# A change to a kernel

A Trainium2 kernel in raw Bass. Each change is traced through the code before it is run; then its result is given, and at the end why.

## The inputs

From the reference program:

~~~python
kernel_name = 'mk_adj_preln_d4_adj_r2_e1b605'
~~~

The reference program's inputs, by name, type and shape:

~~~text
x: float32 [128, 128, 128]
adj: float32 [128, 128]
L0_gnn_Wg0: float32 [128, 128]
L0_gnn_bg0: float32 [128]
L0_gnn_Wg1: float32 [128, 128]
L0_gnn_bg1: float32 [128]
L0_gnn_Wih: float32 [4, 512, 128]
L0_gnn_Whh: float32 [4, 512, 128]
L0_gnn_bih: float32 [4, 512]
L0_gnn_bhh: float32 [4, 512]
L1_gnn_Wqkv: float32 [128, 384]
L1_gnn_Wo: float32 [128, 128]
L2_gnn_W: float32 [3, 128, 128]
L2_gnn_bias: float32 [128]
L3_gnn_W_lin: float32 [128, 128]
L3_gnn_W_val: float32 [128, 128]
L3_gnn_a: float32 [4, 32]
L3_gnn_W_out: float32 [128, 128]
L3_gnn_src: int32 [256]
L3_gnn_dst: int32 [256]
~~~

## The kernel

This version passes the check below. Parts that the changes do not touch are left out, as marked.

~~~python
from contextlib import ExitStack
import concourse.bass as bass
from concourse import mybir
F32 = mybir.dt.float32
F32R = mybir.dt.float32r
I32 = mybir.dt.int32
ALU = mybir.AluOpType
ACT = mybir.ActivationFunctionType
AXX = mybir.AxisListType.X
P = 128
EPS = 1e-5
LOG_EPS = 1e-8
NEG = -1e30
CUT = -3e38
SLOPE = 0.2
I, F, G, O = range(4)
def sync_names(nc, ctx, names):
    return {n: ctx.enter_context(nc.semaphore(n)) for n in names.split()}
def four_layers(nc, x_in, adj, adjT, Wg0, bg0, Wg1, bg1, WihT, WhhT, bihT, bhhT, WqkvT, Wo, W2, bias2,
                WlvT, a_col, WoutT, src_row, src_col, dst_row, dst_col, out):
    B = x_in.shape[0]
    T = C = P
    SKIPS = WihT.shape[1] // (4 * P)
    HEADS = a_col.shape[1]
    DH = C // HEADS
    E = src_row.shape[1]
    EC = E // P
    NB = 16
    TURNS = B // NB
    with ExitStack() as ctx:
        def sb(name, shape, dt=F32):
            return ctx.enter_context(nc.sbuf_tensor(name, shape, dt))
        passed = ctx.enter_context(nc.semaphore("passed"))
        def wait_apart(eng, sem, value):
            eng.wait_ge(sem, value)
            eng.sem_inc(passed, 1)
        def scope():
            stack = ctx.enter_context(ExitStack())
            return stack, lambda name, shape, dt=F32: stack.enter_context(nc.sbuf_tensor(name, shape, dt))
        x = sb("x", [P, B, C])
        ps = ctx.enter_context(nc.psum_tensor("ps", [P, 8, 512], F32))
# ... lines 42 to 46 left out
        b_lstm = sb("b_lstm", [P, SKIPS * 4])
        adjT_sb = sb("adjT_sb", [P, P])
        m_qk = sb("m_qk", [P, P])
        w_vo = sb("w_vo", [P, P])
        adj_causal = sb("adj_causal", [P, P])
        adj_ul = sb("adj_ul", [P, 2, P])
        diag_bc = sb("diag_bc", [P, P])
        w2_sb = sb("w2_sb", [P, 3, P])
        bias2_bc = sb("bias2_bc", [P, P])
        lv_hi = sb("lv_hi", [P, 2 * P], F32R)
        lv_lo = sb("lv_lo", [P, 2 * P], F32R)
        w_out = sb("w_out", [P, P])
        a_blk = sb("a_blk", [P, HEADS])
        iota_p = sb("iota_p", [P, EC])
        hot_s = sb("hot_s", [P, E])
        hot_d = sb("hot_d", [P, E], F32R)
        hot_sd = sb("hot_sd", [P, E], F32R)
        hot_sT = sb("hot_sT", [P, EC, P])
        hot_dT = sb("hot_dT", [P, EC, P])
        same = sb("same", [P, EC, E])
        cut_f = sb("cut_f", [P, E])
        cut_b = sb("cut_b", [P, E])
        log_a = sb("log_a", [P, EC])
        half = sb("half", [P, NB])
        stats = sb("stats", [P, NB, 6])
        mv = sb("mv", [P, NB, 2])
        rstd = sb("rstd", [P, NB])
        shift = sb("shift", [P, NB])
        hn = sb("hn", [P, NB, C])
        def norm_stats(b0, k, n, done, slot=0):
            for j in range(k, k + n):
                nc.vector.bn_stats(stats[:, slot + j],
                                   x[:, bass.ds(b0 + j, 1), :].rearrange("p a c -> p (a c)")).then_inc(done, 1)
        def norm_aggr(k, n, done):
            for j in range(k, k + n):
                nc.vector.bn_aggr(mv[:, j], stats[:, j]).then_inc(done, 1)
        def norm_apply(b0, k, n, done, slot=0):
            for j in range(k, k + n):
                nc.vector.tensor_scalar(hn[:, slot + j], x[:, bass.ds(b0 + j, 1), :].rearrange("p a c -> p (a c)"),
                                        mv[:, slot + j, 0:1], rstd[:, slot + j:slot + j + 1], ALU.subtract,
                                        ALU.mult).then_inc(done, 1)
        GB = NB // 2
        A = [sync_names(nc, ctx, " ".join(f"{n}{g}" for n in
                                          "a_stats a_aggr a_var a_rstd a_nmean a_shift a_hn a_axp a_ax a_w0p a_w0 a_up a_u a_Hp a_H a_gatep "
                                          "a_gate a_Hlo a_part a_cell a_tanh a_hid a_h32 a_lo a_lo_end a_outp a_out".split()))
             for g in range(2)]
        def sa(g, name):
            return A[g][f"{name}{g}"]
        def turn_start(i):
            return 0 if isinstance(i, int) and i == TURNS else i * NB
        def make_rstd(pool, i, g):
            wait_apart(pool, sa(g, "a_aggr"), i * GB + GB)
            r = rstd[:, g * GB:(g + 1) * GB]
            nc.gpsimd.tensor_scalar(r, mv[:, g * GB:(g + 1) * GB, 1], EPS, None, ALU.add).then_inc(sa(g, "a_var"), 1)
            pool.wait_ge(sa(g, "a_var"), i + 1)
            nc.gpsimd.tensor_tensor(r, r, half[:, 0:GB], ALU.pow).then_inc(sa(g, "a_rstd"), 1)
            sh = shift[:, g * GB:(g + 1) * GB]
            nc.gpsimd.tensor_scalar(sh, mv[:, g * GB:(g + 1) * GB, 0], -1.0, None, ALU.mult).then_inc(
                sa(g, "a_nmean"), 1)
            pool.wait_ge(sa(g, "a_rstd"), i + 1)
            pool.wait_ge(sa(g, "a_nmean"), i + 1)
            nc.gpsimd.tensor_tensor(sh, sh, r, ALU.mult).then_inc(sa(g, "a_shift"), 1)
        def relu_norm(act, i, g, k, n):
            if k == 0:
                act.wait_ge(sa(g, "a_shift"), i + 1)
            for j in range(g * GB + k, g * GB + k + n):
                nc.scalar.activation(hn[:, j], x[:, bass.ds(turn_start(i) + j, 1), :].rearrange("p a c -> p (a c)"),
                                     ACT.Relu, bias=shift[:, j:j + 1], scale=rstd[:, j:j + 1]).then_inc(
                                         sa(g, "a_hn"), 1)
        part0, tmp0 = scope()
        w_hi = tmp0("w_hi", [P, 2, SKIPS, 4, P], F32R)
        w_lo = tmp0("w_lo", [P, 2, SKIPS, 4, P], F32R)
        part, tmp = scope()
        w_raw = tmp("w_raw", [P, 2, SKIPS * 4 * P])
        w_lv = tmp("w_lv", [P, 2 * P])
        b0_col = tmp("b0_col", [P, 1])
        b1_bc = tmp("b1_bc", [P, P])
        b0_part = tmp("b0_part", [P, P])
        b_ih = tmp("b_ih", [P, SKIPS * 4])
        b_hh = tmp("b_hh", [P, SKIPS * 4])
        adj_sb = tmp("adj_sb", [P, P])
        wqkvT = tmp("wqkvT", [P, 3, P])
        wo_sb = tmp("wo_sb", [P, P])
        adj_diag = tmp("adj_diag", [P, P])
        a_sb = tmp("a_sb", [P, HEADS])
        iota_e = tmp("iota_e", [P, E])
        ends_row = tmp("ends_row", [P, 2, E], I32)
        ends_rowf = tmp("ends_rowf", [P, 2, E])
# ... lines 135 to 145 left out
        S = sync_names(nc, ctx, "ld_e ld_x0 ld_lstm ld_w ld_x1 ld_x pool_made dve_made w_high w_low pool_link dve_link "
                                "act_link pe_srt pe_w pe_b0 pe_adj")
        with nc.Block() as block:
# ... lines 149 to 174 left out
                def link(ins):
                    n[0] += 1
                    ins.then_inc(S["pool_link"], 1)
                    pool.wait_ge(S["pool_link"], n[0])
# ... lines 179 to 207 left out
            def _(dve):
                n = [0]
                def link(ins):
                    n[0] += 1
                    ins.then_inc(S["dve_link"], 1)
                    dve.wait_ge(S["dve_link"], n[0])
# ... lines 214 to 231 left out
                for g in range(2):
                    wait_apart(dve, sa(g, "a_stats"), GB)
                    norm_aggr(g * GB, GB, sa(g, "a_aggr"))
                dve.wait_ge(S["pe_srt"], 1)
# ... lines 236 to 271 left out
            def _(act):
                for g in range(2):
                    relu_norm(act, 0, g, 0, GB)
                act.wait_ge(S["ld_lstm"], n_lstm)
                for k in range(2):
                    nc.scalar.activation(hi_all[k], w_all[k], ACT.Copy).then_inc(S["w_high"], 1)
                act.wait_ge(S["ld_w"], n_w)
                nc.scalar.activation(lv_hi[:], w_lv[:], ACT.Copy).then_inc(S["w_high"], 1)
                act.wait_ge(S["dve_made"], 4)
                act.wait_ge(S["pool_made"], 2)
                nc.scalar.activation(log_a[:], rank[:], ACT.Ln).then_inc(S["act_link"], 1)
# ... lines 283 to 292 left out
                                               ends_colf[:, c], start=(c == 0), stop=(c == EC - 1))
                ins.then_inc(S["pe_srt"], 1)
                pe.wait_ge(S["ld_w"], n_w)
                pe.wait_ge(S["pool_made"], 2)
                nc.tensor.matmul(ps[:, 2, 0:P], ones[:], adj_diag[:], start=True, stop=True)
                nc.tensor.matmul(ps[:, 5, 0:P], ones[:], adjT_sb[:], start=True, stop=True)
                nc.tensor.matmul(ps[:, 3, 0:P], wqkvT[:, 0], wqkvT[:, 1], start=True, stop=True)
                nc.tensor.matmul(ps[:, 3, P:2 * P], wqkvT[:, 2], wo_sb[:], start=True, stop=True).then_inc(
                    S["pe_w"], 1)
                pe.wait_ge(S["dve_made"], 2)
                for c in range(EC):
                    ins = nc.tensor.matmul(ps[:, 4, c * P:(c + 1) * P], hot_s[:, c * P:(c + 1) * P], adj_sb[:],
                                           start=True, stop=True)
                ins.then_inc(S["pe_adj"], 1)
                pe.wait_ge(S["dve_made"], 3)
                nc.tensor.matmul(ps[:, 6, 0:P], b0_part[:], w_g[:, 1], start=True, stop=True).then_inc(S["pe_b0"], 1)
        part.close()
        CH = GB * T // 512
        CB = 512 // T
        hT = tmp0("hT", [P, 2, GB, T])
        u = tmp0("u", [P, 2, GB, C])
        H = tmp0("H", [P, 2, GB, T])
        H_hi = tmp0("H_hi", [P, 2, GB, T], F32R)
        H_lo = tmp0("H_lo", [P, 2, GB, T], F32R)
        hid_hi = tmp0("hid_hi", [P, 2, 512], F32R)
        hid_lo = tmp0("hid_lo", [P, 2, 512], F32R)
        gate = tmp0("gate", [P, 2, 4, 512])
        cell = tmp0("cell", [P, 2, 512])
        hid = tmp0("hid", [P, 2, 512])
        tanh_c = tmp0("tanh_c", [P, 2, 512])
        steps = []
        for p in range(1, SKIPS + 1):
            nb = min(GB, 512 // (T // p))
            for b0 in range(0, GB, nb):
                steps += [(p, j, j == p - 1, b0, nb, T // p) for j in range(p)]
        NS = len(steps)
        gates_of = [(I, G, O) if st[1] == 0 else (I, G, F, O) for st in steps]
        gates_before = [sum(len(z) for z in gates_of[:k]) for k in range(NS + 1)]
        parts_before = [sum(2 for st in steps[:k] if st[1] > 0) for k in range(NS + 1)]
        TG, TP = gates_before[NS], parts_before[NS]
        A0, OUT, W0, U1, A1, STEP = range(6)
        ITEMS = STEP + NS
        STATS_AT = {U1: (0, 3), A1: (3, 3), STEP: (6, 2)}
        AGGR_AT = STEP + 1
        APPLY_AT = {STEP + 3: (0, 1), STEP + 4: (1, 2), STEP + 5: (3, 2), STEP + 6: (5, 1), STEP + 8: (6, 1),
                    STEP + 9: (7, 1)}
        def interleave(engine, parts):
            def turn(i, first, last):
                for n in range(ITEMS):
                    for do, g, behind in parts:
                        if n >= behind:
                            do(i, g, n - behind, not last, not first)
                        elif not first:
                            do(i - 1, g, n - behind + ITEMS, True, True)
            turn(0, True, False)
            with engine.Fori(1, TURNS - 1) as i:
                turn(i, False, False)
            turn(TURNS - 1, False, True)
            for n in range(OUT + 1 + max(behind for _, _, behind in parts)):
                for do, g, behind in parts:
                    if n < behind:
                        do(TURNS - 1, g, n - behind + ITEMS, False, True)
                    elif n - behind == OUT:
                        do(TURNS, g, OUT, False, True)
        def gate_bank(g, k, m):
            return ps[:, 4 * g + (gates_before[k] + m) % 4]
        def at(buf, p, j, b0, nb, w):
            return buf[:, b0:b0 + nb, j:j + p * (w - 1) + 1:p]
        apart = [k > 0 and steps[k][0] == steps[k - 1][0] and steps[k][1] == 0 for k in range(NS)]
        inner = [not st[2] or apart[k + 1] for k, st in enumerate(steps[:-1])]
        def lo_sem(g, k):
            return sa(g, "a_lo" if inner[k] else "a_lo_end")
        def lo_count(i, k):
            kinds = [z == inner[k] for z in inner]
            return i * sum(kinds) + sum(kinds[:k + 1])
        def flat(buf, nb, w):
            return buf[:, 0:nb * w].rearrange("p (b w) -> p b w", b=nb)
        def hidden(k, g):
            p, j, last, b0, nb, w = steps[k]
            if last:
                return [at(h[:, g], p, j, b0, nb, w) for h in (H, H_hi, H_lo)]
            return [flat(h[:, g], nb, w) for h in (hid, hid_hi, hid_lo)]
        ld_x1, ld_x = (S["ld_x1"], 16), (S["ld_x"], 16 * (TURNS - 2))
        with nc.Block() as block:
            @block.gpsimd
            def _(pool):
                def item(i, g, n, more, _):
                    k = n - STEP
                    if 0 <= k < NS - 1 and inner[k]:
                        h32, h_hi, h_lo = hidden(k, g)
                        pool.wait_ge(sa(g, "a_h32"), i * (NS - 1) + k + 1)
                        nc.gpsimd.tensor_tensor(h_lo, h32, h_hi.bitcast(F32), ALU.subtract).then_inc(
                            sa(g, "a_lo"), 1)
                    if n == AGGR_AT:
                        make_rstd(pool, i + 1, g)
                interleave(pool, [(item, 0, 0), (item, 1, 1)])
            @block.vector
            def _(dve):
                def norm_piece(i, g, n):
                    if n in STATS_AT:
                        if (g, n) == (0, min(STATS_AT)):
                            dve.wait_ge(*(ld_x1 if isinstance(i, int) and i == 1 else ld_x))
                        norm_stats(turn_start(i) + g * GB, *STATS_AT[n], sa(g, "a_stats"), g * GB)
                    elif n == AGGR_AT:
                        wait_apart(dve, sa(g, "a_stats"), i * GB + GB)
                        norm_aggr(g * GB, GB, sa(g, "a_aggr"))
                def item(i, g, n, more, before):
                    if n == W0:
                        for c in range(CH):
                            dve.wait_ge(sa(g, "a_w0p"), i * CH + c + 1)
                            nc.vector.tensor_tensor(
                                hT[:, g, c * CB:(c + 1) * CB], ps[:, 4 * g + 2 + c].rearrange("p (b t) -> p b t", b=CB),
                                cut0[:].unsqueeze(1).to_broadcast([P, CB, T]), ALU.max).then_inc(sa(g, "a_w0"), 1)
                    elif n == U1:
                        for c in range(CH):
                            dve.wait_ge(sa(g, "a_up"), i * CH + c + 1)
                            nc.vector.tensor_tensor(
                                u[:, g, c * CB:(c + 1) * CB], ps[:, 4 * g + 2 + c].rearrange("p (b c) -> p b c", b=CB),
                                add1[:].unsqueeze(1).to_broadcast([P, CB, C]), ALU.add).then_inc(sa(g, "a_u"), 1)
                        norm_piece(i + 1, g, n)
                    elif n == A1:
                        for c in range(CH):
                            dve.wait_ge(sa(g, "a_H"), i * CH + c + 1)
                            nc.vector.scalar_tensor_tensor(
                                H_lo[:, g, c * CB:(c + 1) * CB].rearrange("p b t -> p (b t)"), ps[:, 4 * g + c], 0.0,
                                H_hi[:, g, c * CB:(c + 1) * CB].rearrange("p b t -> p (b t)").bitcast(F32),
                                ALU.max, ALU.subtract).then_inc(sa(g, "a_Hlo"), 1)
                        norm_piece(i + 1, g, n)
                    elif n == OUT and before:
                        for c in range(CH):
                            dve.wait_ge(sa(g, "a_outp"), i * CH - CH + c + 1)
                            xs = x[:, bass.ds(i * NB - NB + g * GB + c * CB, CB), :]
                            nc.vector.tensor_tensor(xs, xs, ps[:, 4 * g + 2 + c].rearrange("p (b c) -> p b c", b=CB),
                                                    ALU.add).then_inc(sa(g, "a_out"), 1)
                    elif n >= STEP:
                        k = n - STEP
# ... lines 429 to 431 left out
                        cc = flat(cell[:, g], nb, w)
                        dve.wait_ge(sa(g, "a_gate"), n0 + 2)
                        if j == 0:
                            nc.vector.tensor_tensor(cc, gi, gg, ALU.mult).then_inc(sa(g, "a_cell"), 1)
                        else:
                            nc.vector.tensor_tensor(gi, gi, gg, ALU.mult).then_inc(sa(g, "a_part"), 1)
                            dve.wait_ge(sa(g, "a_gate"), n0 + 3)
                            nc.vector.tensor_tensor(cc, cc, gf, ALU.mult).then_inc(sa(g, "a_part"), 1)
                            dve.wait_ge(sa(g, "a_part"), i * TP + parts_before[k] + 2)
                            nc.vector.tensor_tensor(cc, cc, gi, ALU.add).then_inc(sa(g, "a_cell"), 1)
                        norm_piece(i + 1, g, n)
                        h32, h_hi, _lo = hidden(k, g)
                        tc = flat(tanh_c[:, g], nb, w)
                        dve.wait_ge(sa(g, "a_tanh"), i * NS + k + 1)
                        if k < NS - 1:
                            nc.vector.tensor_tensor(h_hi, go, tc, ALU.mult).then_inc(sa(g, "a_hid"), 1)
                            nc.vector.tensor_tensor(h32, go, tc, ALU.mult).then_inc(sa(g, "a_h32"), 1)
                            if not inner[k]:
                                dve.wait_ge(sa(g, "a_h32"), i * (NS - 1) + k + 1)
                                nc.vector.tensor_tensor(_lo, h32, h_hi.bitcast(F32), ALU.subtract).then_inc(
                                    sa(g, "a_lo_end"), 1)
                        else:
                            nc.vector.tensor_tensor(h32, go, tc, ALU.mult).then_inc(sa(g, "a_hid"), 1)
                interleave(dve, [(item, 0, 0), (item, 1, 1)])
            @block.scalar
            def _(act):
# ... lines 458 to 470 left out
                def gates(i, g, n, *_):
                    k = n - STEP
                    if k >= 0:
                        p, j, last, b0, nb, w = steps[k]
                        for m, z in enumerate(gates_of[k]):
                            act.wait_ge(sa(g, "a_gatep"), i * TG + gates_before[k] + m + 1)
                            if apart[k] and z == O:
                                act.wait_ge(sa(g, "a_h32"), i * (NS - 1) + k)
                            nc.scalar.activation(gate[:, g, z, 0:nb * w], gate_bank(g, k, m)[:, 0:nb * w],
                                                 ACT.Tanh if z == G else ACT.Sigmoid,
                                                 bias=b_lstm[:, 4 * (p - 1) + z:4 * (p - 1) + z + 1]).then_inc(
                                                     sa(g, "a_gate"), 1)
                def cell_tanh(i, g, n, more, _):
                    k = n - STEP
                    if k >= 0:
                        nb, w = steps[k][4:]
                        act.wait_ge(sa(g, "a_cell"), i * NS + k + 1)
                        nc.scalar.activation(tanh_c[:, g, 0:nb * w], cell[:, g, 0:nb * w],
                                             ACT.Tanh).then_inc(sa(g, "a_tanh"), 1)
                        if n in APPLY_AT:
                            relu_norm(act, i + 1, g, *APPLY_AT[n])
# ... lines 492 to 494 left out
            def _(pe):
                def term(g, k, m, z, src, v_hi, v_lo, start, stop, half):
                    p, _, _, _, nb, w = steps[k]
                    dst = gate_bank(g, k, m)[:, 0:nb * w]
                    if half == 0:
                        nc.tensor.matmul(dst, w_hi[:, src, p - 1, z], v_hi, start=start, stop=False)
                        return nc.tensor.matmul(dst, w_lo[:, src, p - 1, z], v_hi, start=False, stop=False)
                    return nc.tensor.matmul(dst, w_hi[:, src, p - 1, z], v_lo, start=False, stop=stop)
                def input_share(i, g, n, *_):
                    k = n - STEP
                    if k >= 0 and steps[k][1] > 0:
                        p, j, _, b0, nb, w = steps[k]
                        for m, z in enumerate(gates_of[k]):
                            pe.wait_ge(sa(g, "a_gate"), i * TG + gates_before[k] + m - 3)
                            for part in (0, 1):
                                term(g, k, m, z, 0, at(H_hi[:, g], p, j, b0, nb, w), at(H_lo[:, g], p, j, b0, nb, w),
                                     True, False, part)
                def step(i, g, k):
                    p, j, last, b0, nb, w = steps[k]
                    gates = list(enumerate(gates_of[k]))
                    if k == 0:
                        pe.wait_ge(sa(g, "a_Hlo"), i * CH + CH)
                    if j == 0:
                        v = (at(H_hi[:, g], p, j, b0, nb, w), at(H_lo[:, g], p, j, b0, nb, w))
# ... lines 519 to 522 left out
                    if k > 0 and not apart[k]:
                        pe.wait_ge(sa(g, "a_hid"), i * NS + k)
                    for m, z in gates[:2]:
                        if apart[k] and gates_before[k] + m >= 4:
                            pe.wait_ge(sa(g, "a_gate"), i * TG + gates_before[k] + m - 3)
                        term(g, k, m, z, src, *v, j == 0, True, 0)
                    if k > 0 and not apart[k]:
# ... lines 530 to 532 left out
                    for m, z in gates[:2]:
                        term(g, k, m, z, src, *v, j == 0, True, 1).then_inc(sa(g, "a_gatep"), 1)
                    for m, z in gates[2:]:
                        if apart[k]:
                            pe.wait_ge(sa(g, "a_gate"), i * TG + gates_before[k] + m - 3)
                        term(g, k, m, z, src, *v, j == 0, True, 0)
                        term(g, k, m, z, src, *v, j == 0, True, 1).then_inc(sa(g, "a_gatep"), 1)
                def item(i, g, n, more, before):
                    if n == A0:
                        if before:
                            pe.wait_ge(sa(g, "a_gate"), i * TG)
                        for c in range(CH):
                            pe.wait_ge(sa(g, "a_hn"), i * GB + (c + 1) * CB)
                            for b in range(CB):
                                ins = nc.tensor.matmul(ps[:, 4 * g + c, b * T:(b + 1) * T],
                                                       hn[:, g * GB + c * CB + b], adjT_sb[:], start=True, stop=True)
                            ins.then_inc(sa(g, "a_axp"), 1)
                    elif n == OUT:
                        if before:
                            pe.wait_ge(sa(g, "a_hid"), i * NS)
                            for c in range(CH):
                                for b in range(CB):
                                    ins = nc.tensor.transpose(ps[:, 4 * g + 2 + c, b * T:(b + 1) * T],
                                                              H[:, g, c * CB + b], ident[:])
                                ins.then_inc(sa(g, "a_outp"), 1)
                    elif n == W0:
                        for c in range(CH):
                            pe.wait_ge(sa(g, "a_ax"), i * CH + c + 1)
                            if before:
                                pe.wait_ge(sa(g, "a_out"), i * CH - CH + c + 1)
                            nc.tensor.matmul(ps[:, 4 * g + 2 + c], w_g[:, 0],
                                             u[:, g, c * CB:(c + 1) * CB].rearrange("p b t -> p (b t)"),
                                             start=True, stop=True).then_inc(sa(g, "a_w0p"), 1)
                    elif n == U1:
                        for c in range(CH):
                            pe.wait_ge(sa(g, "a_w0"), i * CH + c + 1)
                            for b in range(CB):
                                ins = nc.tensor.matmul(ps[:, 4 * g + 2 + c, b * C:(b + 1) * C],
                                                       hT[:, g, c * CB + b], w_g[:, 1], start=True, stop=True)
                            ins.then_inc(sa(g, "a_up"), 1)
                    elif n == A1:
                        for c in range(CH):
                            pe.wait_ge(sa(g, "a_u"), i * CH + c + 1)
                            for b in range(CB):
                                ins = nc.tensor.matmul(ps[:, 4 * g + c, b * T:(b + 1) * T], u[:, g, c * CB + b],
                                                       adjT_sb[:], start=True, stop=True)
                            ins.then_inc(sa(g, "a_Hp"), 1)
                    else:
                        step(i, g, n - STEP)
                interleave(pe, [(input_share, 0, 0), (input_share, 1, 1), (item, 0, 0), (item, 1, 1)])
        part0.close()
        part, tmp = scope()
        W1 = 4
        QB = NB // W1
        hT1 = tmp("hT1", [P, W1, QB, T])
        hmT = tmp("hmT", [P, W1, QB, T])
        val = tmp("val", [P, W1, QB, C])
        prob = tmp("prob", [P, W1, QB, T])
        probT = tmp("probT", [P, W1, QB, T])
        nmax = tmp("nmax", [P, NB])
        rsum = tmp("rsum", [P, NB])
        rinv = tmp("rinv", [P, NB])
        S = sync_names(nc, ctx, "b_stats b_aggr b_var b_rstd b_hn b_hTp b_hT b_qp b_q b_vp b_v b_sp b_s b_max b_e b_pTp "
                                "b_pT b_op b_inv b_o")
        HT, PT, QK, VAL, SCORE, OUT1, EXP, STATS, APPLY = range(9)
        BESIDE = [(HT, 0), (PT, 2), (QK, 0), (VAL, 0), (EXP, 1), (SCORE, 0), (STATS, 0), (OUT1, 2), (APPLY, 1)]
        def pipeline(engine, stage):
            def turn(i, first, last):
                for step in range(W1):
                    for what, behind in BESIDE:
                        g = step - behind
                        if g >= 0:
                            stage(i, what, g, not last, not first)
                        elif not first:
                            stage(i - 1, what, g + W1, True, True)
            turn(0, True, False)
            with engine.Fori(1, TURNS - 1) as i:
                turn(i, False, False)
            turn(TURNS - 1, False, True)
            for step in range(max(behind for _, behind in BESIDE)):
                for what, behind in BESIDE:
                    if behind > step:
                        stage(TURNS - 1, what, step - behind + W1, False, True)
        BANK = {HT: (0, 0), QK: (1, 1), VAL: (2, 2), PT: (3, 3), SCORE: (4, 5), OUT1: (6, 7)}
        def bank(what, g):
            return ps[:, BANK[what][g % 2]]
        def by4(ap, n=QB):
            return ap.rearrange("p (b t) -> p b t", b=n)
        def group_rstd(pool, s, count, g):
            r = rstd[:, g * QB:(g + 1) * QB]
            wait_apart(pool, s["aggr"], count * QB + QB)
            nc.gpsimd.tensor_scalar(r, mv[:, g * QB:(g + 1) * QB, 1], EPS, None, ALU.add).then_inc(s["var"], 1)
            pool.wait_ge(s["var"], count + 1)
            nc.gpsimd.tensor_tensor(r, r, half[:, 0:QB], ALU.pow).then_inc(s["rstd"], 1)
        NORM = {n: S["b_" + n] for n in ("stats", "aggr", "var", "rstd")}
        with nc.Block() as block:
            @block.gpsimd
            def _(pool):
                def stage(i, what, g, more, before):
                    if what == STATS:
                        group_rstd(pool, NORM, i * W1 + g, g)
                pipeline(pool, stage)
            @block.vector
            def _(dve):
                def stage(i, what, g, more, before):
                    count = i * W1 + g + 1
                    if what == SCORE:
                        dve.wait_ge(S["b_sp"], count)
                        nc.vector.tensor_tensor(prob[:, g], by4(bank(SCORE, g)),
                                                adj_causal[:].unsqueeze(1).to_broadcast([P, QB, T]),
                                                ALU.add).then_inc(S["b_s"], 1)
                        dve.wait_ge(S["b_s"], count)
                        nc.vector.tensor_reduce(nmax[:, g * QB:(g + 1) * QB], prob[:, g], AXX, ALU.max,
                                                negate=True).then_inc(S["b_max"], 1)
                    elif what == STATS:
                        norm_stats(turn_start(i + 1), g * QB, QB, S["b_stats"])
                        wait_apart(dve, S["b_stats"], i * NB + (g + 1) * QB)
                        norm_aggr(g * QB, QB, S["b_aggr"])
                    elif what == OUT1:
                        dve.wait_ge(S["b_e"], count)
                        nc.vector.reciprocal(rinv[:, g * QB:(g + 1) * QB], rsum[:, g * QB:(g + 1) * QB]).then_inc(
                            S["b_inv"], 1)
                        dve.wait_ge(S["b_op"], count)
                        dve.wait_ge(S["b_inv"], count)
                        for b in range(QB):
                            xs = x[:, bass.ds(i * NB + g * QB + b, 1), :].rearrange("p a c -> p (a c)")
                            ins = nc.vector.scalar_tensor_tensor(xs, bank(OUT1, g)[:, b * C:(b + 1) * C],
                                                                 rinv[:, g * QB + b:g * QB + b + 1], xs,
                                                                 ALU.mult, ALU.add)
                        ins.then_inc(S["b_o"], 1)
                    elif what == APPLY:
                        dve.wait_ge(S["b_hTp"], count)
                        dve.wait_ge(S["b_rstd"], count)
                        norm_apply(turn_start(i + 1), g * QB, QB, S["b_hn"])
                pipeline(dve, stage)
            @block.scalar
            def _(act):
                def copy(sem, count, dst, src, done, func=ACT.Copy):
                    act.wait_ge(sem, count)
                    nc.scalar.activation(dst, by4(src), func).then_inc(done, 1)
                def stage(i, what, g, more, before):
# ... lines 674 to 680 left out
                    elif what == EXP:
                        act.wait_ge(S["b_max"], count)
                        for b in range(QB):
                            n = g * QB + b
                            ins = nc.scalar.activation(prob[:, g, b], prob[:, g, b], ACT.Exp, bias=nmax[:, n:n + 1],
                                                       accum_out=rsum[:, n:n + 1])
                        ins.then_inc(S["b_e"], 1)
                    elif what == PT:
                        copy(S["b_pTp"], count, probT[:, g], bank(PT, g), S["b_pT"])
                pipeline(act, stage)
            @block.tensor
            def _(pe):
                def four(dst, product, done):
                    for b in range(QB):
                        ins = product(dst[:, b * T:(b + 1) * T], b)
                    ins.then_inc(done, 1)
                def stage(i, what, g, more, before):
                    count = i * W1 + g + 1
                    if what == HT:
                        if before:
                            pe.wait_ge(S["b_hn"], (count - W1) * QB)
                        four(bank(HT, g), lambda dst, b: nc.tensor.transpose(dst, hn[:, g * QB + b], ident[:]),
                             S["b_hTp"])
                    elif what == QK:
                        pe.wait_ge(S["b_hT"], count)
                        nc.tensor.matmul(bank(QK, g), m_qk[:], hT1[:, g].rearrange("p b t -> p (b t)"),
                                         start=True, stop=True).then_inc(S["b_qp"], 1)
                    elif what == VAL:
                        if before or g > 0:
                            pe.wait_ge(S["b_v"], count - 1)
                        four(bank(VAL, g), lambda dst, b: nc.tensor.matmul(dst, hT1[:, g, b], w_vo[:],
                                                                           start=True, stop=True), S["b_vp"])
                    elif what == SCORE:
                        pe.wait_ge(S["b_q"], count)
                        if before or g > 1:
                            pe.wait_ge(S["b_s"], count - 2)
                        four(bank(SCORE, g), lambda dst, b: nc.tensor.matmul(dst, hmT[:, g, b], hT1[:, g, b],
                                                                             start=True, stop=True), S["b_sp"])
# ... lines 719 to 722 left out
                    elif what == OUT1:
                        pe.wait_ge(S["b_pT"], count)
                        pe.wait_ge(S["b_v"], count)
                        if before or g > 1:
                            pe.wait_ge(S["b_o"], count - 2)
                        four(bank(OUT1, g), lambda dst, b: nc.tensor.matmul(dst, probT[:, g, b], val[:, g, b],
                                                                            start=True, stop=True), S["b_op"])
# ... lines 730 to 736 left out
        S = sync_names(nc, ctx, "c_stats c_aggr c_var c_rstd c_hn c_hr c_xb c_zp c_z0 c_z12 c_op c_o")
        NORM2 = {n: S["c_" + n] for n in ("stats", "aggr", "var", "rstd")}
        def one_behind(engine, spread, gather):
            def turn(i, first, last):
                for g in range(W1):
                    spread(i, g, not last, not first)
                    if g > 0:
                        gather(i, g - 1, not last, not first)
                    elif not first:
                        gather(i - 1, W1 - 1, True, True)
# ... lines 747 to 754 left out
                def relu(i, g):
                    if not (isinstance(i, int) and i == 0):
                        wait_apart(pool, S["c_hn"], (i * W1 - W1 + g + 1) * QB)
                    nc.gpsimd.tensor_scalar(hr[:, g * QB:(g + 1) * QB], hn[:, g * QB:(g + 1) * QB], 0.0, None,
                                            ALU.max).then_inc(S["c_hr"], 1)
                def spread(i, g, more, before):
                    if before:
                        pool.wait_ge(S["c_o"], i * W1 - W1 + g + 1)
                    nc.gpsimd.tensor_tensor(xb[:, g * QB:(g + 1) * QB], x[:, bass.ds(i * NB + g * QB, QB), :],
                                            bias2_bc[:].unsqueeze(1).to_broadcast([P, QB, C]),
                                            ALU.add).then_inc(S["c_xb"], 1)
                    if more:
                        group_rstd(pool, NORM2, i * W1 + g, g)
                def gather(i, g, more, before):
                    if more:
                        relu(i + 1, g)
# ... lines 771 to 775 left out
                def spread(i, g, more, before):
                    dve.wait_ge(S["c_zp"], i * W1 + g + 1)
                    nc.vector.scalar_tensor_tensor(z0[:, g], by4(ps[:, 4 * (g % 2)]), 0.0,
                                                   diag_bc[:].unsqueeze(1).to_broadcast([P, QB, T]),
                                                   ALU.max, ALU.mult).then_inc(S["c_z0"], 1)
                    if more:
                        norm_stats((i + 1) * NB, g * QB, QB, S["c_stats"])
                def gather(i, g, more, before):
                    dve.wait_ge(S["c_xb"], i * W1 + g + 1)
                    dve.wait_ge(S["c_op"], i * W1 + g + 1)
                    nc.vector.tensor_tensor(x[:, bass.ds(i * NB + g * QB, QB), :], by4(ps[:, 4 * (g % 2) + 3]),
                                            xb[:, g * QB:(g + 1) * QB], ALU.add).then_inc(S["c_o"], 1)
                    if more:
                        dve.wait_ge(S["c_rstd"], i * W1 + g + 1)
                        norm_apply((i + 1) * NB, g * QB, QB, S["c_hn"])
                def aggr(i, g, more, before):
                    if more:
                        wait_apart(dve, S["c_stats"], i * NB + (g + 1) * QB)
                        norm_aggr(g * QB, QB, S["c_aggr"])
                def spread_and_aggr(i, g, more, before):
                    spread(i, g, more, before)
                    aggr(i, g, more, before)
                one_behind(dve, spread_and_aggr, gather)
            @block.scalar
            def _(act):
                with act.Fori(0, TURNS) as i:
                    for g in range(W1):
                        act.wait_ge(S["c_zp"], i * W1 + g + 1)
                        nc.scalar.activation(z12[:, g].rearrange("p b k t -> p (b k t)").rearrange(
                            "p (a n) -> p a n", a=2), ps[:, 4 * (g % 2) + 1:4 * (g % 2) + 3],
                                             ACT.Copy).then_inc(S["c_z12"], 1)
            @block.tensor
            def _(pe):
                def spread(i, g, more, before):
                    k = 4 * (g % 2)
                    pe.wait_ge(S["c_hr"], i * W1 + g + 1)
                    if before or g > 1:
                        pe.wait_ge(S["c_z0"], i * W1 + g - 1)
                        pe.wait_ge(S["c_z12"], i * W1 + g - 1)
                    for b in range(QB):
                        nc.tensor.transpose(ps[:, k, b * T:(b + 1) * T], hn[:, g * QB + b], ident[:])
                    for b in range(QB):
                        ins = nc.tensor.matmul(ps[:, k + 1 + b // 2, (b % 2) * 2 * T:(b % 2 + 1) * 2 * T],
                                               hr[:, g * QB + b], adj_ul[:].rearrange("p k t -> p (k t)"),
                                               start=True, stop=True)
                    ins.then_inc(S["c_zp"], 1)
                def gather(i, g, more, before):
                    k = 4 * (g % 2)
                    pe.wait_ge(S["c_z0"], i * W1 + g + 1)
                    pe.wait_ge(S["c_z12"], i * W1 + g + 1)
                    if before or g > 1:
                        pe.wait_ge(S["c_o"], i * W1 + g - 1)
                    for b in range(QB):
                        dst = ps[:, k + 3, b * C:(b + 1) * C]
                        nc.tensor.matmul(dst, z0[:, g, b], w2_sb[:, 0], start=True, stop=False)
                        nc.tensor.matmul(dst, z12[:, g, b, 0], w2_sb[:, 1], start=False, stop=False)
                        ins = nc.tensor.matmul(dst, z12[:, g, b, 1], w2_sb[:, 2], start=False, stop=True)
                    ins.then_inc(S["c_op"], 1)
                one_behind(pe, spread, gather)
        part.close()
        part, tmp = scope()
        NG = B // QB
        HB = QB // 2
        NV = 1
        GH = QB * HEADS
        BH = B * HEADS // P
        xv = tmp("xv", [P, B, C])
        hT_hi = tmp("hT_hi", [P, QB, T], F32R)
        hT_lo = tmp("hT_lo", [P, QB, T], F32R)
        rl = tmp("rl", [P, 2, 512])
        xq_hi = tmp("xq_hi", [P, QB, C], F32R)
        xq_lo = tmp("xq_lo", [P, QB, C], F32R)
        lr = tmp("lr", [P, QB, E])
        lg = tmp("lg", [P, EC, B * HEADS])
        S = sync_names(nc, ctx, "d_stats d_aggr d_var d_rstd d_nmean d_shift d_hns d_hnv d_hTp d_hTh d_hTl d_xp d_xqh d_xql "
                                "d_xv d_zp d_rl d_lr d_lgp d_lg")
        def part_of_x(k):
            return ps[:, 1:3].rearrange("p a (b k c) -> p a b k c", b=2, k=2)[:, :, :, k]
        def by22(buf):
            return buf[:].rearrange("p (a b) c -> p a b c", a=2)
        with nc.Block() as block:
            def steps_of(engine, step):
                step(0, False, 3)
                step(1, True, 3)
                with engine.Fori(2, NG - 3) as n:
                    step(n, True, 3)
                for n in range(NG - 3, NG):
                    step(n, True, NG - 1 - n)
            @block.gpsimd
            def _(pool):
                def scale_and_shift(n, before):
                    wait_apart(pool, S["d_aggr"], n * QB + QB)
                    if before:
                        wait_apart(pool, S["d_hns"], n * (QB - NV))
                        wait_apart(pool, S["d_hnv"], n * NV)
                    nc.gpsimd.tensor_scalar(rstd[:, 0:QB], mv[:, 0:QB, 1], EPS, None, ALU.add).then_inc(S["d_var"], 1)
                    nc.gpsimd.tensor_scalar(shift[:, 0:QB], mv[:, 0:QB, 0], -1.0, None, ALU.mult).then_inc(
                        S["d_nmean"], 1)
                    pool.wait_ge(S["d_var"], n + 1)
                    nc.gpsimd.tensor_tensor(rstd[:, 0:QB], rstd[:, 0:QB], half[:, 0:QB], ALU.pow).then_inc(
                        S["d_rstd"], 1)
                    pool.wait_ge(S["d_nmean"], n + 1)
                    pool.wait_ge(S["d_rstd"], n + 1)
                    nc.gpsimd.tensor_tensor(shift[:, 0:QB], shift[:, 0:QB], rstd[:, 0:QB], ALU.mult).then_inc(
                        S["d_shift"], 1)
                scale_and_shift(0, False)
                with pool.Fori(1, NG) as n:
                    scale_and_shift(n, True)
            @block.vector
            def _(dve):
                def norm_sums(n, before=True, between=None):
                    norm_stats(n * QB, 0, QB, S["d_stats"])
                    if between:
                        between()
                    wait_apart(dve, S["d_stats"], n * QB + QB)
                    if before:
                        wait_apart(dve, S["d_shift"], n)
                    norm_aggr(0, QB, S["d_aggr"])
                def normalise(n, before=True):
                    dve.wait_ge(S["d_shift"], n + 1)
                    if before:
                        dve.wait_ge(S["d_hTp"], n)
                    for j in range(NV):
                        nc.vector.tensor_scalar(hn[:, j], x[:, bass.ds(n * QB + j, 1), :].rearrange("p a c -> p (a c)"),
                                                rstd[:, j:j + 1], shift[:, j:j + 1], ALU.mult, ALU.add).then_inc(
                                                    S["d_hnv"], 1)
                def low_hT(n):
                    dve.wait_ge(S["d_hTh"], n + 1)
                    nc.vector.scalar_tensor_tensor(hT_lo[:], by4(ps[:, 0]), 0.0, hT_hi[:].bitcast(F32),
                                                   ALU.max, ALU.subtract).then_inc(S["d_hTl"], 1)
                def step(n, before, more):
                    dve.wait_ge(S["d_xqh"], n + 1)
                    nc.vector.tensor_tensor(by22(xq_lo), part_of_x(0), by22(xq_hi).bitcast(F32),
                                            ALU.subtract).then_inc(S["d_xql"], 1)
                    if more > 0:
                        low_hT(n + 1)
# ... lines 912 to 917 left out
                    for k in range(2):
                        dve.wait_ge(S["d_rl"], n * 2 + k + 1)
                        nc.vector.scalar_tensor_tensor(
                            lr[:, 2 * k:2 * k + 2].rearrange("p b e -> p (b e)"), ps[:, 3 + k], SLOPE, rl[:, k],
                            ALU.mult, ALU.add).then_inc(S["d_lr"], 1)
                def add_log(n):
                    dve.wait_ge(S["d_lgp"], n + 1)
                    nc.vector.tensor_tensor(lg[:, :, bass.ds(n * GH, GH)],
                                            ps[:, 5, 0:EC * GH].rearrange("p (c m) -> p c m", c=EC),
                                            log_a[:].unsqueeze(2).to_broadcast([P, EC, GH]), ALU.add).then_inc(
                                                S["d_lg"], 1)
# ... lines 929 to 937 left out
            def _(act):
                def relu_norm(n, before=True):
                    act.wait_ge(S["d_shift"], n + 1)
                    if before:
                        act.wait_ge(S["d_hTp"], n)
                    for j in range(NV, QB):
                        nc.scalar.activation(hn[:, j], x[:, bass.ds(n * QB + j, 1), :].rearrange("p a c -> p (a c)"),
                                             ACT.Relu, bias=shift[:, j:j + 1], scale=rstd[:, j:j + 1]).then_inc(
                                                 S["d_hns"], 1)
                def high_hT(n):
                    act.wait_ge(S["d_hTp"], n + 1)
                    nc.scalar.activation(hT_hi[:], by4(ps[:, 0]), ACT.Relu).then_inc(S["d_hTh"], 1)
                def step(n, before, more):
                    act.wait_ge(S["d_xp"], n + 1)
                    nc.scalar.activation(by22(xq_hi), part_of_x(0), ACT.Copy).then_inc(S["d_xqh"], 1)
                    if more > 0:
                        high_hT(n + 1)
                    if more > 1:
                        relu_norm(n + 2)
                    act.wait_ge(S["d_xql"], n + 1)
                    nc.scalar.activation(xv[:, bass.ds(n * QB, QB), :].rearrange("p (k b) c -> p k b c", k=2),
                                         part_of_x(1), ACT.Copy).then_inc(S["d_xv"], 1)
                    for k in range(2):
                        act.wait_ge(S["d_zp"], n * 2 + k + 1)
                        if k == 0 and before:
                            act.wait_ge(S["d_lr"], n * 2)
                        nc.scalar.activation(rl[:, k], ps[:, 3 + k], ACT.Relu, scale=1.0 - SLOPE).then_inc(
                            S["d_rl"], 1)
# ... lines 966 to 970 left out
            def _(pe):
                def transpose(n):
                    pe.wait_ge(S["d_hnv"], (n + 1) * NV)
                    pe.wait_ge(S["d_hns"], (n + 1) * (QB - NV))
                    for b in range(QB):
                        ins = nc.tensor.transpose(ps[:, 0, b * T:(b + 1) * T], hn[:, b], ident[:])
                    ins.then_inc(S["d_hTp"], 1)
                def logits(n, before=True):
                    if before:
                        pe.wait_ge(S["d_lg"], n)
                    pe.wait_ge(S["d_lr"], n * 2 + 2)
                    for b in range(QB):
                        for c in range(EC):
                            col = c * GH + b * HEADS
                            ins = nc.tensor.matmul(ps[:, 5, col:col + HEADS], lr[:, b, c * P:(c + 1) * P], a_blk[:],
                                                   start=True, stop=True)
                    ins.then_inc(S["d_lgp"], 1)
# ... lines 988 to 1022 left out
        S = sync_names(nc, ctx, "e_lgTp e_fb e_m e_sub e_exp e_exTp e_ex e_denp e_inv e_att e_xvh e_xvl e_vp e_va "
# ... lines 1024 to 1026 left out
            def _(sp):
                with sp.Fori(0, NG) as n:
                    sp.wait_ge(S["e_o"], n + 1)
                    sp.dma_start(out[bass.ds(n * QB, QB)].rearrange("b t c -> t b c"),
                                 x[:, bass.ds(n * QB, QB), :]).then_inc(S["e_st"], 16)
                sp.wait_ge(S["e_st"], 16 * NG)
            @block.gpsimd
            def _(pool):
                def low_values(n):
                    pool.wait_ge(S["e_xvh"], n + 1)
                    nc.gpsimd.tensor_tensor(xv_lo[:], xv[:, bass.ds(n * QB, QB), :].rearrange("p b c -> p (b c)"),
                                            xv_hi[:].bitcast(F32), ALU.subtract).then_inc(S["e_xvl"], 1)
                with pool.Fori(0, NG) as n:
                    low_values(n)
# ... lines 1041 to 1057 left out
                def attention(n):
                    cols = bass.ds(n * GH, GH)
                    nc.vector.reciprocal(att[:, :, cols], ps[:, 2:2 + EC, cols]).then_inc(S["e_inv"], 1)
                    dve.wait_ge(S["e_inv"], n + 1)
                    nc.vector.tensor_tensor(att[:, :, cols], att[:, :, cols], ex[:, :, cols], ALU.mult).then_inc(
                        S["e_att"], 1)
                def weigh(n):
                    dve.wait_ge(S["e_att"], n + 1)
                    for k in range(2):
                        for c in range(EC):
                            if k == 0:
                                dve.wait_ge(S["e_vp"], n * EC + c + 1)
                            nc.vector.tensor_tensor(
                                va[:, c, k * HB:(k + 1) * HB].rearrange("p b (h d) -> p (b h) d", h=HEADS),
                                ps[:, c, k * HB * C:(k + 1) * HB * C].rearrange("p (n d) -> p n d", d=DH),
                                att[:, c, bass.ds(n * GH + k * HB * HEADS, HB * HEADS)].unsqueeze(2).to_broadcast(
                                    [P, HB * HEADS, DH]),
                                ALU.mult).then_inc(S["e_va"], 1)
                def finish(n):
                    xs = x[:, bass.ds(n * QB, QB), :]
                    dve.wait_ge(S["e_op"], n + 1)
                    nc.vector.tensor_tensor(xs, xs, by4(ps[:, 7]), ALU.add).then_inc(S["e_o"], 1)
# ... lines 1080 to 1088 left out
                def high_values(n, before):
                    if before:
                        act.wait_ge(S["e_vp"], n * EC)
                        act.wait_ge(S["e_xvl"], n)
                    nc.scalar.activation(xv_hi[:], xv[:, bass.ds(n * QB, QB), :].rearrange("p b c -> p (b c)"),
                                         ACT.Copy).then_inc(S["e_xvh"], 1)
                def copy_y(n):
                    act.wait_ge(S["e_yp"], n + 1)
                    nc.scalar.activation(y3[:], by4(ps[:, 6]), ACT.Copy).then_inc(S["e_y"], 1)
# ... lines 1098 to 1126 left out
                def values(n):
                    pe.wait_ge(S["e_xvh"], n + 1)
                    pe.wait_ge(S["e_xvl"], n + 1)
                    for c in range(EC):
                        nc.tensor.matmul(ps[:, c], hot_d[:, c * P:(c + 1) * P], xv_hi[:], start=True, stop=False)
                        nc.tensor.matmul(ps[:, c], hot_d[:, c * P:(c + 1) * P], xv_lo[:], start=False,
                                         stop=True).then_inc(S["e_vp"], 1)
                def aggregate(n):
                    for b in range(QB):
                        if b % HB == 0:
                            pe.wait_ge(S["e_va"], (2 * n + b // HB + 1) * EC)
                        for c in range(EC):
                            ins = nc.tensor.matmul(ps[:, 6, b * T:(b + 1) * T], va[:, c, b], hot_sT[:, c],
                                                   start=(c == 0), stop=(c == EC - 1))
                    ins.then_inc(S["e_yp"], 1)
                def project(n, before):
                    pe.wait_ge(S["e_y"], n + 1)
                    if before:
                        pe.wait_ge(S["e_o"], n)
                    for b in range(QB):
                        ins = nc.tensor.matmul(ps[:, 7, b * C:(b + 1) * C], y3[:, b], w_out[:], start=True, stop=True)
                    ins.then_inc(S["e_op"], 1)
# ... lines 1149 to 1158 left out
def kernel(x, adj, L0_gnn_Wg0, L0_gnn_bg0, L0_gnn_Wg1, L0_gnn_bg1, L0_gnn_Wih, L0_gnn_Whh, L0_gnn_bih, L0_gnn_bhh,
# ... lines 1160 to 1164 left out
    def lay(a):
        return np.ascontiguousarray(a)
# ... lines 1167 to 1184 left out
    for name, a in laid.items():
        a = lay(a)
        arrays[f"in_{name}"] = a
        args[name] = nc.dram_tensor(f"in_{name}", a.shape, mybir.dt.from_np(a.dtype), kind="ExternalInput").ap()
    out = nc.dram_tensor("out", x.shape, F32, kind="ExternalOutput").ap()
# ... lines 1190 to 1192 left out
~~~

## The check

Each version is built for the chip and then run in the instruction-level simulator with its race detector on. The run must end, and the outputs must be finite and agree with the reference within bounds. A version can fail by a data race, a semaphore race, a deadlock, NaN or inf, wrong values, a read of memory that it has not written, or a refusal by the build. The simulator fills memory that was never written with NaN and refuses most reads of bytes that still belong to an earlier tile.

## Change 1, to the kernel above

~~~diff
--- before.py
+++ after.py
@@ -332,7 +332,7 @@
         TG, TP = gates_before[NS], parts_before[NS]
         A0, OUT, W0, U1, A1, STEP = range(6)
         ITEMS = STEP + NS
-        STATS_AT = {U1: (0, 3), A1: (3, 3), STEP: (6, 2)}
+        STATS_AT = {U1: (0, 2), A1: (2, 2), STEP: (4, 2), STEP+1: (6, 2)}
         AGGR_AT = STEP + 1
         APPLY_AT = {STEP + 3: (0, 1), STEP + 4: (1, 2), STEP + 5: (3, 2), STEP + 6: (5, 1), STEP + 8: (6, 1),
                     STEP + 9: (7, 1)}
~~~

### Trace

1. One hunk. `STATS_AT` goes from three entries (U1, A1, STEP, with 3, 3, 2 batches) to four (U1, A1, STEP, STEP+1, with 2 each). It steers `norm_stats` in the Vector `norm_piece`: slots of `stats`, slices of `x`, semaphore `a_stats{g}`. `AGGR_AT = STEP + 1` is unchanged.

2. Coverage of the slots. The pairs (0,2), (2,2), (4,2), (6,2) cover j = 0..7, which is GB = NB//2 = 8. Each group still receives eight `bn_stats`, in slots g*8..g*8+7, all inside `stats` [P, 16, 6]. `a_stats{g}` would still rise by 8 per turn, so the count matches `i * GB + GB`. No slot is missed or written twice.

3. Does the guard on loading x move? `(g, n) == (0, min(STATS_AT))` has min = U1 = 3 both before and after. The wait on `ld_x1` or `ld_x` therefore still precedes the first statistics read of a turn. Group 1 runs one item behind on the same in-order queue. This closes.

4. Keys against branches. A0..STEP are 0..5, so STEP = 5 and STEP+1 = 6. `AGGR_AT` is also 6. `norm_piece` reads:
   `if n in STATS_AT:` ... `norm_stats(...)`
   `elif n == AGGR_AT:` `wait_apart(dve, sa(g, "a_stats"), i * GB + GB)` `norm_aggr(g * GB, GB, sa(g, "a_aggr"))`.
   Can both run at n = 6? The two are arms of one if/elif. At n = 6 the first arm is taken because 6 is now a key. For n = 3, 4, 5 the first arm is taken too, and for n = 7 and above neither. The aggregation arm is unreachable in every turn and for both groups.

5. Is there another source of `a_aggr`? The printed set-up block issues `norm_aggr(g * GB, GB, sa(g, "a_aggr"))` once per group, leaving `a_aggr0 = a_aggr1 = 8`. Every later increment came from the dead arm. Phases B, C and D use their own semaphores.

6. Who waits on it? In the second Block, the Pool `item` has `if n == AGGR_AT: make_rstd(pool, i + 1, g)`. Its first wait is `wait_apart(pool, sa(g, "a_aggr"), i * GB + GB)`. In turn 0, group 0, the argument is 1, so the value is 16. `a_aggr0` stays at 8.

7. Does Pool reach that wait? At n = 5, k = 0: the first steps for p = 1 are two, since nb = min(8, 512//128) = 4. So apart[1] is true and inner[0] is true. Pool waits `a_h32` >= 1, and the Vector branch `if k < NS - 1` increments it at k = 0. At n = 6, group 0, k = 1: step 1 is last, and step 2 either has another p or does not exist, so inner[1] is false and Pool has no low-part work. It goes directly to the wait for 16 and stays there. The edit changes no earlier wait of the other engines in turn 0.

8. Does the rest stop too? Pool never issues the `a_var`, `a_rstd`, `a_nmean` and `a_shift` increments for turn 1. ScalarE in `cell_tanh` reaches `APPLY_AT[STEP + 3] = (0, 1)` at the latest and calls `relu_norm(act, 1, g, 0, 1)`, where k == 0 waits `a_shift >= 2`; its value is 1. No further `a_hn` increments come, so PE in turn 1 at A0 would wait `a_hn` >= 12 with the count at 8. Pool also stops supplying `a_lo`. PE's wait for it lies in lines not shown, but the result does not depend on it. The middle trips of the Fori and the last turn are never completed. If they were reached, they would wait for still larger counts.

9. Could a race come first? Was the removed `wait_apart` on `a_stats` the order between `bn_stats` and `bn_aggr`? It leaves together with its reader, so no unordered read of `stats` arises in turn 0. The set-up `bn_aggr` reads lie in the earlier Block, ahead of Pool's turn-0 use. `mv` is not rewritten, and `rstd` and `shift` are not rewritten because Pool is held before them. The moved `bn_stats` only read `x`, behind the same load wait, while the first x write at OUT needs `before`, hence turn 1. Nothing printed shows an earlier race or a bad value.

10. Weighing. The slot split is sound, but the new key STEP+1 shadows `AGGR_AT` in the elif. Pool then waits for `a_aggr0 >= 16` with only 8 increments in existence, on every schedule. The forecast is a hang in the first turn, before any output is stored.

Verdict before the run: it deadlocks (chance of passing: 2 in 100).

### Result

The version deadlocked.

~~~text
DeadlockException: Deadlock detected!
simulate(): machine quiescent with 53 timeline(s) still parked — deadlock:
  core 0 I-1491: parked on SemWait { wait: SyncWait { sync_type: semaphore, id: 116, ant_name: Some("a_gatep0"), wait_mode: sem_ge_imm, wait_value: Some(10), wait_reg: None }, receive_overhead_ns: 8 }
  core 0 I-2555: parked on SemWait { wait: SyncWait { sync_type: semaphore, id: 124, ant_name: Some("a_lo0"), wait_mode: sem_ge_imm, wait_value: Some(2), wait_reg: None }, receive_overhead_ns: 29 }
[cut]
~~~

## Trying a fix

Steps 4 to 7 found it. Pool, held at group 0's item 6 on `a_aggr0`, never adds k = 2's `a_lo0` increment, so the wait for 2 (likely PE's) parks; `a_gatep0` 10 is step 3's first gate. The message is cut. Item 6 must run both arms.

~~~diff
--- before.py
+++ after.py
@@ -394,5 +394,5 @@
                             dve.wait_ge(*(ld_x1 if isinstance(i, int) and i == 1 else ld_x))
                         norm_stats(turn_start(i) + g * GB, *STATS_AT[n], sa(g, "a_stats"), g * GB)
-                    elif n == AGGR_AT:
+                    if n == AGGR_AT:
                         wait_apart(dve, sa(g, "a_stats"), i * GB + GB)
                         norm_aggr(g * GB, GB, sa(g, "a_aggr"))
~~~

At item 6 Vector issues the last two `bn_stats`, waits for `a_stats` at `i * GB + GB`, then runs `norm_aggr`. All eight increments precede that wait, so `a_aggr0` and `a_aggr1` reach 16 in turn 0. Aggregation and `make_rstd` keep their item, leaving the `mv`, `rstd` and `APPLY_AT` orders unchanged. The new wait needs only earlier Vector work. A fault hidden by the deadlock is a small remaining risk. Chance of passing: 95 in 100.

The patched version passed the check.

The run confirms that both arms can run at item 6 and that the change's four-entry split passes; the patched version was not run on a chip. The patch cures the fault: the missing `a_aggr` increments are issued again. It keeps the whole change, and `AGGR_AT` stays where it was. The parked `a_lo0` wait was put on PE as likely, from left-out lines. The printed code shows no second place to mend.

## Why change 1 failed

An if/elif runs one arm, so a key added to `STATS_AT` hides any later arm that tests the same number. Before the change the last key was STEP, one below `AGGR_AT`, and the two arms of `norm_piece` could not meet. A chip would hang too: the semaphore wait cannot be met, and the Trainium skill's page on debugging hangs lists unsatisfiable waits as a cause of hangs (not run).

The trace in hindsight. Steps 4 to 6 decided it. Step 8 is false where it says "ScalarE in `cell_tanh` reaches `APPLY_AT[STEP + 3] = (0, 1)` at the latest". That `relu_norm` belongs to k = 3 and follows `a_cell` >= 4, while the gates of k = 3 are never all made, so it is not reached. PE's wait for 12 in turn 1 is likely not met with either, since PE likely stops in turn 0 for want of `a_lo0`. That path, which step 8 left open because it rests on unprinted lines, is the one the message reports. The patched version passed with the slot split of step 2 in place, which agrees with step 10's "The slot split is sound".

To carry over. When a schedule table gains a key and its reader is an if/elif chain, compare the new key with the constants tested in the later arms, and count the increments of the arm that would be shadowed.
